# A change to a kernel

A Trainium2 kernel in raw Bass. Each change is traced through the code before it is run; then its result is given, and at the end why.

## The inputs

From the reference program:

~~~python
kernel_name = 'mk_cond_seq_d2_seqx_r2_1e7950'
~~~

The reference program's inputs, by name, type and shape:

~~~text
x: float32 [32, 128, 512]
cond_2048: float32 [32, 1024]
mask_BxS_ff1: float32 [32, 128]
mask_BxSx1_fk1: float32 [32, 128, 1]
L0_cond_norm_w: float32 [512]
L0_cond_norm_b: float32 [512]
L0_cond_q_w: float32 [512, 512]
L0_cond_q_b: float32 [512]
L0_cond_k_w: float32 [512, 512]
L0_cond_k_b: float32 [512]
L0_cond_v_w: float32 [512, 512]
L0_cond_v_b: float32 [512]
L0_cond_emb_w: float32 [1024, 1024]
L0_cond_emb_b: float32 [1024]
L0_cond_sb_norm_w: float32 [512]
L0_cond_sb_norm_b: float32 [512]
L0_cond_out_w: float32 [512, 512]
L0_cond_out_b: float32 [512]
L1_cond_ln_w: float32 [512]
L1_cond_ln_b: float32 [512]
L1_cond_Wq: float32 [512, 512]
L1_cond_bq: float32 [512]
L1_cond_Wk: float32 [512, 512]
L1_cond_bk: float32 [512]
L1_cond_Wv: float32 [512, 512]
L1_cond_bv: float32 [512]
L1_cond_W_emb: float32 [1024, 1024]
L1_cond_b_emb: float32 [1024]
L1_cond_ln2_w: float32 [512]
L1_cond_ln2_b: float32 [512]
L1_cond_W_out: float32 [512, 512]
L1_cond_b_out: float32 [512]
~~~

## The kernel

This version passes the check below. Parts that the changes do not touch are left out, as marked.

~~~python
from contextlib import ExitStack
import concourse.bass as bass
from concourse import mybir
F32 = mybir.dt.float32
F32R = mybir.dt.float32r
ALU = mybir.AluOpType
ACT = mybir.ActivationFunctionType
AX = mybir.AxisListType
P = 128
GROUP = 2
EPS = 1e-5
MASKED = -1000000.0
# ... lines 13 to 21 left out
    def __init__(self, sem, first=0):
        self.sem, self.first = sem, first
def done(stage, at):
    if at.reg is None and at.const < stage.first:
        return stage.always
    return stage.sem, (at + (1 - stage.first)).value()
# ... lines 28 to 31 left out
def build(nc, t, out):
    B, T, D = t["x"].shape
    TE = t["cond_2048"].shape[1]
    C = D // P
    KE = TE // P
    N = GROUP * P
    G = B // GROUP
    assert T == P and B % (2 * GROUP) == 0 and 4 * B == P
    layers = [
        dict(H=16, nw=t["L0_cond_norm_w"], nb=t["L0_cond_norm_b"],
             W=[t["L0_cond_q_w"], t["L0_cond_k_w"], t["L0_cond_v_w"], t["L0_cond_out_w"]],
             b=[t["L0_cond_q_b"], t["L0_cond_k_b"], t["L0_cond_v_b"], t["L0_cond_out_b"]],
             ew=t["L0_cond_emb_w"], eb=t["L0_cond_emb_b"], w2=t["L0_cond_sb_norm_w"], b2=t["L0_cond_sb_norm_b"],
             mask=t["mask_BxS_ff1"]),
        dict(H=8, nw=t["L1_cond_ln_w"], nb=t["L1_cond_ln_b"],
             W=[t["L1_cond_Wq"], t["L1_cond_Wk"], t["L1_cond_Wv"], t["L1_cond_W_out"]],
             b=[t["L1_cond_bq"], t["L1_cond_bk"], t["L1_cond_bv"], t["L1_cond_b_out"]],
             ew=t["L1_cond_W_emb"], eb=t["L1_cond_b_emb"], w2=t["L1_cond_ln2_w"], b2=t["L1_cond_ln2_b"],
             mask=t["mask_BxSx1_fk1"].rearrange("b s o -> b (s o)")),
# ... lines 51 to 54 left out
    WQ, WK, WV, WO = range(4)
    mask_bias = [nc.dram_tensor(f"mask_bias{l}", [B, P], F32, kind="Internal").ap() for l in range(2)]
    middle = nc.dram_tensor("between_layers", [B, T, D], F32, kind="Internal").ap()
    with ExitStack() as ctx:
# ... lines 59 to 70 left out
        hi = [{j: w_hi[:, p] for j, p in place[l].items()} for l in range(2)]
        lo = [{j: w_lo[:, p] for j, p in place[l].items()} for l in range(2)]
# ... lines 73 to 75 left out
        VALUE_BIAS, OUT_BIAS, QUERY_BIAS, NORM_ROWS = (0, 3), (1, 0), 2, ((2, 3), (4, 5))
# ... lines 77 to 83 left out
        pick = sb("pick", [P, 2 * B])
# ... lines 85 to 87 left out
        x_in = sb("x_in", [P, 2, D])
        xn = sb("xn", [P, 2, D])
# ... lines 90 to 106 left out
        x_res = sb("x_res", [P, 2, D])
        x_out = x_res
# ... lines 109 to 111 left out
        raw = [{j: [halves[1 + j][:, i] for i in range(2)] for j in (WQ, WK, WV)},
               {j: [halves[r][:, i] for i in range(2)] for j, r in ((WK, 1), (WV, 2), (WQ, 1), (WO, 3))}]
        raw[0][WO] = [q_t[:, 1, :].rearrange("p (c n) -> p c n", c=C // 2), v_s[:, 1]]
        cond_rows = v_s[0:B, 0].rearrange("p a b -> p (a b)")
        tanh_rows = z_s[0:B].rearrange("p a n -> p (a n)")
        silu_rows = yn[0:B].rearrange("p a n -> p (a n)")
        mask_rows = [z_a[0:B, l * P:(l + 1) * P] for l in range(2)]
        mask_tmp = [z_a[0:B, 2 * P:4 * P], th[0:B, 0:2 * P]]
# ... lines 120 to 123 left out
        emb_bias = [y_s, spare]
        emb_sum = [yn[:, 0, :], spare[:]]
        bank = [ctx.enter_context(nc.psum_tensor(f"bank{i}", [P, D], F32)) for i in range(8)]
# ... lines 127 to 135 stand in the diff
        per_seq = prob[:].rearrange("p a h n -> p (a h n)").rearrange("p (j d) -> p j d", d=D)
        k_tok = [per_seq[:, b, :] for b in range(GROUP)]
# ... lines 138 to 147 left out
        consts = sem("consts")
        Stage.always = (consts, 1)
        cond_in, cond_act, cond_pe, cond_dve = (sem(f"cond_{n}") for n in ("in", "act", "pe", "dve"))
        mask_in, mask_cut, mask_saved, mask_pe, mask_ready = (
# ... lines 152 to 159 left out
        qcol_in, kcol_in, late_in, out_in = (sem(n) for n in ("qcol_in", "kcol_in", "late_in", "out_in"))
# ... lines 161 to 164 left out
        w_split = [[sem(f"w_split{l}{j}") for j in range(4)] for l in range(2)]
        SPLITS = [{j: 1 + ((l, j) == (0, WQ)) for j in range(4)} for l in range(2)]
# ... lines 167 to 169 left out
        s = stages("stats aggr rstd_a rstd_b neg_mean xn_full xn_turned xt_high xt_low "
                   "ka_pe kb_pe ka_out kb_out v_pe v_add v_mask mask_now qk_pe pv "
                   "y_norm stats2 aggr2 rstd2_a rstd2_b neg_mean2 yn_full h_pe z_a_full z_full tanh_full s_full "
                   "s_high s_low o_pe o_out res_full y_pe")
        s |= stages("pa_pe pb_pe pa_out pb_out masked0 masked1 masked2 masked3 neg0 neg1 neg2 neg3 "
                    "exp0 exp1 exp2 exp3 rec pt_pe0 pt_pe1 pt_pe2 pt_pe3 pt_out0 pt_out1 pt_out2 pt_out3 pv_out")
        s |= stages("kt_pe kt_out qt_out att_out kmax0 kmax1 kexp0 kexp1 krec q_pe q_add qmax qsub qexp qsum qrec", B)
        s |= stages("xn_centred xn_scaled", GROUP)
        for n in ("x_in_full", "res_in", "stored", "mask_row_in"):
            s[n] = [Stage(sem(f"{n}{b}")) for b in range(GROUP)]
        s["mask_pair_in"] = Stage(sem("mask_pair_in"), B)
        src = [t["x"], middle]
        dst = [middle, out]
        def pair(i):
            return At(None, i * GROUP) if 0 <= i < 2 * G else None
# ... lines 185 to 189 left out
        def loop(eng, step, first, last, recount=None):
# ... lines 191 to 200 left out
        LAST0 = At(None, B - 1)
# ... lines 202 to 205 left out
        def sequence(dram, at):
            if at.reg is None:
                return dram[at.const]
            return dram[bass.ds(at.value(), 1)].rearrange("o t d -> (o t) d")
# ... lines 210 to 218 left out
        def _(sp):
# ... lines 220 to 225 left out
            def load_wide(l, j, row, signal):
                load_row(layers[l]["b"][j], row, signal)
            def load_weight(l, j):
                rows = layers[l]["W"][j].rearrange("(i c p) n -> i p c n", i=2, p=P)
                for i in range(2):
                    sp.dma_start(raw[l][j][i], rows[i]).then_inc(weight_in(l, j, i)[0], 16)
# ... lines 232 to 240 left out
            def load_x(l, n, b):
                if l == 1 and n.reg is None:
                    sp.wait_ge(*landed(s["stored"], n + (-B), b))
                if n.reg is not None or n.const >= GROUP:
                    sp.wait_ge(*done(s["xn_full"], n + (b - 2)))
                    sp.wait_ge(*done(s["stats"], n + (b - 2)))
                sp.dma_start(x_in[:, b, :], sequence(src[l], n + (b - B * l))).then_inc(s["x_in_full"][b].sem, 16)
            def load_front(l, n):
                for b in range(GROUP):
                    load_x(l, n, b)
            def load_mask(f, b):
                sp.wait_ge(mask_saved, 16)
# ... lines 253 to 256 left out
            def load_mask_pair(f):
                sp.wait_ge(*done(s["kb_out"], f + (-GROUP)))
                at = f + (-B)
                flat = mask_bias[1].rearrange("(o b) p -> o (b p)", o=1)
                row = (flat[:, at.const * P:at.const * P + N] if at.reg is None
                       else flat[:, bass.ds(at.value() * P, N)])
                sp.dma_start(mask_pair[:], row.broadcast_to([P, N])).then_inc(s["mask_pair_in"].sem, 16)
            def load_back(l, k, b):
                sp.wait_ge(*landed(s["stored"], k + (-GROUP), b))
                sp.dma_start(x_res[:, b, :], sequence(src[l], k + (b - B * l))).then_inc(s["res_in"][b].sem, 16)
            def store(l, at, b, buf=x_out):
                sp.wait_ge(*done(s["o_out"], at))
                sp.dma_start(sequence(dst[l], at + (-B * l)), buf[:, b, :]).then_inc(s["stored"][b].sem, 16)
            def start():
                load_front(0, pair(0))
                load_weight(0, WQ)
                load_weight(0, WK)
                load_col(0, QB, WQ, qcol_in)
                load_weight(0, WV)
                sp.dma_start(cond_rows, t["cond_2048"]).then_inc(cond_in, 16)
                load_col(0, KB, WK, kcol_in)
                load_front(0, pair(1))
                for l in range(2):
                    sp.dma_start(mask_rows[l], layers[l]["mask"]).then_inc(mask_in, 16)
                load_weight(0, WO)
                load_emb(0, range(4))
                load_emb_bias(0, par_in[0])
                load_wide(0, WV, VALUE_BIAS[0], par_in[0])
                for j in (WQ, WK):
                    sp.wait_ge(w_split[0][j], SPLITS[0][j])
                    load_emb(0, (4 + 2 * j, 5 + 2 * j))
                load_wide(0, WO, OUT_BIAS[0], par_in[0])
# ... lines 289 to 291 left out
                sp.dma_start(mask_bias[0], mask_tmp[0][:, P:2 * P]).then_inc(mask_saved, 16)
# ... lines 293 to 296 left out
                for i, name in ((W2, "w2"), (B2, "b2"), (KB, WK)):
                    load_col(1, i, name, par_in[1])
                sp.wait_ge(mask_cut, 4)
                sp.dma_start(mask_bias[1], mask_tmp[1][:, P:2 * P]).then_inc(mask_saved, 16)
                load_emb_bias(1, eb1_in)
            def step0(i, n, f, k, late, slot):
                load_front(1 if i == G - 2 else 0, n)
                load_back(0, k, 0)
                if i == 0:
                    load_back(0, k, 1)
# ... lines 307 to 309 left out
                if late:
                    store(0, late, 1)
                if i != 0:
                    load_back(0, k, 1)
                load_mask(f, 1)
                if i == 0:
# ... lines 316 to 336 stand in the diff
                load_mask_pair(n)
                sp.wait_ge(*done(s["v_add"], LAST0))
# ... lines 339 to 347 stand in the diff
                else:
                    store(1, late + (-1), 0)
                    load_back(1, k, 0)
                    store(1, late, 1)
                load_back(1, k, 1)
# ... lines 353 to 361 stand in the diff
            steps(sp, step0, (0,))
            loop(sp, step0, *LOOPS[0])
# ... lines 364 to 373 left out
        def _(pool):
# ... lines 375 to 381 left out
            pool.tensor_tensor(pick[:], ident[:, 0:2 * B], ident[:, 2 * B:4 * B], ALU.add).then_inc(consts, 1)
            def rsqrt(b, which, mv, a_in, rs, nm, at, dst_free):
# ... lines 384 to 390 left out
                pool.wait_ge(*done(s[rs], at))
                pool.wait_ge(*done(s[nm], at))
# ... lines 393 to 404 stand in the diff
                w, bias = (wide[:, row, :] for row in NORM_ROWS[l])
                row = xn[:, b, :]
                pool.wait_ge(*done(s["xn_centred"], n + (b - 1)))
                pool.nop(nofuse=True)
                pool.tensor_scalar(row, x_in[:, b, :], mean, scale, ALU.add, ALU.mult).then_inc(s["xn_centred"].sem, 1)
# ... lines 410 to 413 left out
                pool.wait_ge(*done(s["xn_full"], n + (b - 1)))
                pool.tensor_tensor(row, row, bias, ALU.add).then_inc(s["xn_full"].sem, 1)
# ... lines 416 to 418 left out
            def v_mask(f, slot, b):
                at = f + b
                now = mask_col[:, at.const:at.const + 1] if at.reg is None else mask_col[:, bass.ds(at.value(), 1)]
# ... lines 422 to 424 left out
                pool.wait_ge(*done(s["v_add"], at))
# ... lines 426 to 428 left out
            def add_shift(k, b):
                pool.wait_ge(*done(s["z_a_full"], k + b))
                pool.wait_ge(*done(s["s_full"], k + (b - 2)))
# ... lines 432 to 438 stand in the diff
                    pool.wait_ge(*done(s["stats"], k + b))
                pool.tensor_tensor(buf[:, b, :], buf[:, b, :], wide[:, OUT_BIAS[l], :], ALU.add
                                   ).then_inc(s["res_full"].sem, 1)
# ... lines 442 to 448 stand in the diff
                pool.wait_ge(warm, 1)
                pool.wait_ge(mask_ready, 1)
                for b in range(GROUP):
                    v_mask(pair(0), 0, b)
            def step0(i, n, f, k, late, slot):
# ... lines 454 to 458 left out
                residual(0, k, 0)
                norm1(1 if i in (G - 2, G - 1) else 0, n, 1)
                norm2(k, 0)
                residual(0, k, 1)
                v_mask(f, slot, 0)
                if i == 0:
                    pool.wait_ge(film_dve, 3)
# ... lines 466 to 476 stand in the diff
                norm2(k, 0)
                v_mask(f, slot, 0)
                norm2(k, 1)
                if i == G:
                    pool.wait_ge(out_in, 16)
                residual(1, k, 0)
# ... lines 483 to 499 stand in the diff
            steps(pool, step0, (G - 3, G - 2, G - 1))
            steps(pool, step1, (G, G + 1))
# ... lines 502 to 504 left out
        def _(act):
# ... lines 506 to 509 left out
            act.wait_ge(consts, 1)
# ... lines 511 to 514 left out
            def high_part(l, j, some=range(C)):
                if l == 1:
                    act.wait_ge(*done(s[{WK: "pb_pe", WV: "kb_pe", WQ: "v_pe", WO: "o_pe"}[j]], LAST0))
                for c in some:
                    act.wait_ge(*weight_in(l, j, c // 2))
                    a = raw[l][j][c // 2][:, c % 2]
                    act.activation(hi[l][j][:, c], a, ACT.Copy, scale=0.5 if j == WO else 1.0).then_inc(w_high[l][j], 1)
            def xt_high(n, slot, b):
                act.wait_ge(*done(s["xn_turned"], n + b))
                act.activation(xt_hi[:, slot, :, b * P:(b + 1) * P], chunks(bank[FIRST["X"][b]][:]), ACT.Copy
                               ).then_inc(s["xt_high"].sem, 1)
            def q_out(f, slot, pair):
                act.wait_ge(*done(s["pa_pe" if pair == 0 else "pb_pe"], f))
                act.wait_ge(*done(s["qk_pe"], f + (-GROUP - 1)))
                from_bank = bank[FIRST["Q"][pair]][:].rearrange("p (c n) -> p c n", c=2)
# ... lines 530 to 561 left out
            def film1(k, b, bk=SECOND):
                at = k + (b - B)
                act.wait_ge(*done(s["h_pe"], k + b))
                act.wait_ge(*done(s["s_full"], k + (b - 2)))
                for c in range(C):
                    scale, shift = (film_ab[:, 1, i, c, at.const:at.const + 1] if at.reg is None
                                    else film_ab[:, 1, i, c, bass.ds(at.value(), 1)] for i in range(2))
                    last = act.activation(z_s[:, b, c * P:(c + 1) * P], bank[bk["H"][b]][:, c * P:(c + 1) * P],
                                          ACT.Identity, bias=shift, scale=scale)
                last.then_inc(s["z_full"].sem, 1)
            def tanh(k, b):
                act.wait_ge(*done(s["z_full"], k + b))
                act.wait_ge(*done(s["s_low"], k + (b - 1)))
                act.wait_ge(*done(s["s_high"], k + (b - 1)))
                act.activation(th[:], z_s[:, b, :], ACT.Tanh, scale=0.5).then_inc(s["tanh_full"].sem, 1)
# ... lines 577 to 588 left out
            def q_exps(f, slot, b):
                act.wait_ge(*done(s["qsub"], f + b))
                v = q_exp[:, slot, b, :]
                act.activation(v, v, ACT.Exp).then_inc(s["qexp"].sem, 1)
            def kt_out(k, b, bk=SECOND):
                act.wait_ge(*done(s["kt_pe"], k + b))
                act.wait_ge(*done(s["pv"], k + (b - GROUP)))
                act.activation(k_tok[b], bank[bk["KT"][b]][:], ACT.Copy).then_inc(s["kt_out"].sem, 1)
            def qt_out(k, b, bk=SECOND):
                act.wait_ge(*done(s["qk_pe"], k + b))
                act.wait_ge(*done(s["y_pe"], k + (b - GROUP)))
                act.activation(q_feat[b], bank[bk["QT"][b]][:], ACT.Copy).then_inc(s["qt_out"].sem, 1)
# ... lines 601 to 620 left out
            def step0(i, n, f, k, late, slot):
# ... lines 622 to 627 left out
                if i == 0:
                    act.wait_ge(w_split[0][WO], 1)
# ... lines 630 to 646 left out
                if i == G - 2:
                    high_part(1, WK, (0, 1))
                prob_turned(k, 1, (2, 3))
                if i == G - 2:
                    high_part(1, WK, (2, 3))
                y_t_out(k, 1)
                if i == 0:
                    act.wait_ge(mask_saved, 32)
                tanh(k, 0)
# ... lines 656 to 658 left out
                if i == G - 2:
                    high_part(1, WV)
            def step_mixed(i, n, f, k, late, slot):
                tanh(late + (-1), 1)
# ... lines 663 to 665 left out
                prob_turned(k, 0, (0,))
                exps(k, 0, (2,))
# ... lines 668 to 673 stand in the diff
                y_t_out(k, 0)
# ... lines 675 to 683 stand in the diff
                xt_high(n, 1 - slot, 1)
                s_high(k, 0)
                k_exps(f, slot, 0)
                k_exps(f, slot, 1)
                q_exps(f, slot, 0)
                q_exps(f, slot, 1)
            def step1(i, n, f, k, late, slot):
                kt_out(k, 0)
                if i == G:
                    tanh(late + (-1), 1)
                qt_out(k, 0)
                kt_out(k, 1)
                if i != G:
                    q_exps(k, 1 - slot, 1)
                s_high(late + (-1), 1)
                qt_out(k, 1)
                k_exps(f, slot, 0)
                k_exps(f, slot, 1)
                if i == G:
                    high_part(1, WO)
                    act.wait_ge(film_dve, 6)
                film1(k, 0)
                tanh(k, 0)
                q_exps(f, slot, 0)
                s_high(k, 0)
                film1(k, 1)
                xt_high(n, 1 - slot, 0)
                xt_high(n, 1 - slot, 1)
                tanh(k, 1)
            def drain(k, f):
                kt_out(k, 0)
                qt_out(k, 0)
                kt_out(k, 1)
                q_exps(k, 0, 1)
                s_high(k + (-GROUP), 1)
                qt_out(k, 1)
# ... lines 720 to 735 stand in the diff
                    tanh(f, b)
                    s_high(f, b)
# ... lines 738 to 746 left out
        def _(dve):
            dve.wait_ge(consts, 1)
# ... lines 749 to 754 left out
            def low_part(l, j, some=range(C)):
                for c in some:
                    dve.wait_ge(w_high[l][j], c + 1)
                    last = dve.scalar_tensor_tensor(out=lo[l][j][:, c], in0=raw[l][j][c // 2][:, c % 2],
                                                    scalar=0.5 if j == WO else 1.0,
                                                    in1=hi[l][j][:, c].bitcast(F32), op0=ALU.mult, op1=ALU.subtract)
                if C - 1 in some:
                    last.then_inc(w_split[l][j], 1)
            def embed_sum(l, part, b):
# ... lines 764 to 773 left out
                dve.tensor_tensor(emb_sum[l][0:2 * B], bank[b][0:2 * B, :], emb_bias[l][0:2 * B, :], ALU.add
                                  ).then_inc(emb_dve, 1)
                dve.tensor_copy(emb_sum[l][2 * B:4 * B], bank[b][2 * B:4 * B, :]).then_inc(emb_dve, 1)
            def film(l, b):
                per_col = lambda i: col[:, l, i, :].rearrange("p (c o) -> p c o", o=1).broadcast_to([P, C, B])
# ... lines 779 to 786 left out
            def moments(which, b, src_ap, st, ag, at):
# ... lines 788 to 790 left out
                dve.wait_ge(*done(s["xn_full" if which == 0 else "yn_full"], at + (-2)))
# ... lines 792 to 796 left out
            def first_norm(b):
# ... lines 798 to 808 left out
                dve.scalar_tensor_tensor(out=row, in0=row, scalar=v[:, 9:10], in1=bias, op0=ALU.mult, op1=ALU.add
                                         ).then_inc(s["xn_full"].sem, 1)
            def xt_low(n, slot, b):
                dve.wait_ge(*done(s["xt_high"], n + b))
                hs = xt_hi[:, slot, :, b * P:(b + 1) * P]
                dve.tensor_tensor(xt_lo[:, slot, :, b * P:(b + 1) * P], chunks(bank[FIRST["X"][b]][:]), hs.bitcast(F32),
                                  ALU.subtract).then_inc(s["xt_low"].sem, 1)
            def softmax(k, b, some):
                if 0 in some:
                    dve.wait_ge(*landed(s["mask_row_in"], k, b))
                row = mask_row[:, b, :].rearrange("p (o n) -> p o n", o=1).broadcast_to([P, HC0, P])
                for c in some:
                    heads = slice(HC0 * c, HC0 * (c + 1))
                    dve.wait_ge(*done(s["qk_pe"], k + b))
                    dve.wait_ge(*done(s[f"pt_pe{c}"], k + (b - 2)))
                    dve.tensor_tensor(prob[:, b, heads, :], bank[c][:].rearrange("p (r n) -> p r n", r=HC0), row,
                                      ALU.add).then_inc(s[f"masked{c}"].sem, 1)
                    dve.wait_ge(*done(s[f"masked{c}"], k + b))
                    dve.tensor_reduce(neg_max[:, b, heads], prob[:, b, heads, :], AX.X, ALU.max, negate=True
                                      ).then_inc(s[f"neg{c}"].sem, 1)
# ... lines 829 to 832 left out
            def v_add(l, bk, f, slot, b):
                dve.wait_ge(*done(s["v_pe"], f + b))
                dve.wait_ge(*done(s["pv"], f + (b - 2 * GROUP)))
                dve.tensor_tensor(v_s[:, slot, b, :], bank[bk["V"][b]][:], wide[:, VALUE_BIAS[l], :], ALU.add
                                  ).then_inc(s["v_add"].sem, 1)
            def y_norm(l, k, kslot, b, bk=SECOND):
                dve.wait_ge(*done(s["y_pe"], k + b))
                dve.wait_ge(*done(s["stats2"], k + (b - 1)))
                dve.wait_ge(*done(s["yn_full"], k + (b - 1)))
                if l == 0:
                    dve.wait_ge(*done(s["rec"], k + b))
                    yb, h, rc = bank[FIRST["Y"][b]], H0, rec0[:, b, :]
                else:
                    dve.wait_ge(*done(s["qrec"], k + b))
                    yb, h, rc = bank[bk["Y"][b]], H1, q_rec[:, kslot, b, :]
                hv = lambda ap: ap.rearrange("p (h e) -> p h e", h=h)
                dve.tensor_tensor(hv(y_s[:]), hv(yb[:]),
                                  rc.rearrange("p (h o) -> p h o", o=1).broadcast_to([P, h, D // h]),
                                  ALU.mult).then_inc(s["y_norm"].sem, 1)
                dve.wait_ge(*done(s["y_norm"], k + b))
                moments(1, b, y_s[:], "stats2", "aggr2", k + b)
# ... lines 854 to 856 left out
                dve.tensor_tensor(chunks(z_a[:]), chunks(bank[FIRST["H"][b]][:]), film_of(0, 0, k + b),
                                  ALU.mult).then_inc(s["z_a_full"].sem, 1)
            def silu(k, b):
                dve.wait_ge(*done(s["tanh_full"], k + b))
                dve.wait_ge(*done(s["s_high"], k + (b - 1)))
                dve.wait_ge(*done(s["s_low"], k + (b - 1)))
                dve.scalar_tensor_tensor(out=s_s[:], in0=th[:], scalar=1.0, in1=z_s[:, b, :],
                                         op0=ALU.add, op1=ALU.mult).then_inc(s["s_full"].sem, 1)
            def s_low_part(k, b):
                dve.wait_ge(*done(s["s_high"], k + b))
                dve.wait_ge(*done(s["o_pe"], k + (b - 2)))
                dve.tensor_tensor(s_lo[:, b, :], s_s[:], s_hi[:, b, :].bitcast(F32), ALU.subtract
                                  ).then_inc(s["s_low"].sem, 1)
            def output(bk, at, b, buf=x_res):
                dve.wait_ge(*done(s["o_pe"], at + b))
                dve.wait_ge(*done(s["res_full"], at + b))
                dve.tensor_tensor(buf[:, b, :], bank[bk["O"][b]][:], buf[:, b, :], ALU.add
                                  ).then_inc(s["o_out"].sem, 1)
            def k_soft(f, slot, pair):
                if pair == 0:
                    dve.wait_ge(s["mask_pair_in"].sem, (f + (-B)).value() * (16 // GROUP) + 16)
                out = s["ka_out" if pair == 0 else "kb_out"]
                dve.wait_ge(*done(s["ka_pe" if pair == 0 else "kb_pe"], f))
                dve.wait_ge(*done(s["qk_pe"], f + (-GROUP - 1)))
                from_bank = bank[SECOND["K"][pair]][:].rearrange("p (c n) -> p c n", c=2)
                kv = chunks(k_exp[:, slot, :])
                for j in range(2):
                    c = 2 * pair + j
                    last = dve.scalar_tensor_tensor(out=kv[:, c, :], in0=from_bank[:, j, :], scalar=col[:, 1, KB, c:c + 1],
                                                    in1=mask_pair[:], op0=ALU.add, op1=ALU.add)
                last.then_inc(out.sem, GROUP)
                dve.wait_ge(*done(out, f))
                dve.wait_ge(*done(s[f"kexp{pair}"], f + (-GROUP)))
                dve.tensor_reduce(k_max[:, pair, :], k_exp[:, slot, pair * D:(pair + 1) * D].rearrange("p (g n) -> p g n", n=P),
                                  AX.X, ALU.max, negate=True).then_inc(s[f"kmax{pair}"].sem, GROUP)
# ... lines 892 to 897 left out
            def q_add(bk, f, b):
                dve.wait_ge(*done(s["q_pe"], f + b))
                dve.wait_ge(*done(s["qsub"], f + (b - 1)))
                dve.tensor_tensor(q_tmp[:], bank[bk["Q"][b]][:], wide[:, QUERY_BIAS, :], ALU.add).then_inc(s["q_add"].sem, 1)
            def q_soft(f, slot, b):
# ... lines 903 to 908 left out
                dve.tensor_tensor(q_exp[:, slot, b, :].rearrange("p (h e) -> p h e", h=H1), qv,
                                  q_max[:].rearrange("p (h o) -> p h o", o=1).broadcast_to([P, H1, DH1]),
                                  ALU.subtract).then_inc(s["qsub"].sem, 1)
            def q_sums(f, slot, b):
                dve.wait_ge(*done(s["qexp"], f + b))
                dve.wait_ge(*done(s["qrec"], f + (b - 1)))
                dve.tensor_reduce(q_sum[:], q_exp[:, slot, b, :].rearrange("p (h e) -> p h e", h=H1), AX.X, ALU.add
                                  ).then_inc(s["qsum"].sem, 1)
                dve.wait_ge(*done(s["qsum"], f + b))
                dve.wait_ge(*done(s["y_norm"], f + (b - 2 * GROUP)))
                dve.reciprocal(q_rec[:, slot, b, :], q_sum[:]).then_inc(s["qrec"].sem, 1)
# ... lines 920 to 926 left out
                    last = dve.tensor_tensor(chunks(kv_blocks[b])[q2, :, q2], chunks(bank[bk["KV"][b]][:])[q2, :, q2],
                                             rc.broadcast_to([DH1, C, DH1]), ALU.mult)
                last.then_inc(s["att_out"].sem, 1)
            def start():
# ... lines 931 to 948 left out
                dve.tensor_copy(mask_col[:], bank[4][:, 0:2 * B]).then_inc(mask_ready, 1)
# ... lines 950 to 954 left out
                v_add(0, FIRST, f, 0, 0)
                cut_mask(1)
                v_add(0, FIRST, f, 0, 1)
# ... lines 958 to 960 left out
            def step0(i, n, f, k, late, slot):
                if late:
                    film_scale(late + (-1), 1)
                softmax(k, 0, (0, 1))
                if i == 0:
                    film(0, 5)
                if late:
                    silu(late + (-1), 1)
                softmax(k, 0, (2,))
                if late:
                    s_low_part(late + (-1), 1)
                softmax(k, 0, (3,))
                stats1(n, 0)
                softmax(k, 1, (0, 1, 2))
                if late:
                    output(FIRST, late + (-1), 1)
                if i == 0:
                    embed_sum(1, 0, 6)
                softmax(k, 1, (3,))
                stats1(n, 1)
                sums_inverse(k, 0)
                y_norm(0, k, 1 - slot, 0)
                sums_inverse(k, 1)
                v_add(0, FIRST, f, slot, 0)
                if i == 0:
                    embed_sum(1, 1, 6)
                if i == 0:
                    dve.wait_ge(mask_saved, 16)
                    dve.wait_ge(film_dve, 3)
                film_scale(k, 0)
                if i == G - 2:
                    low_part(1, WK, (0, 1))
                silu(k, 0)
                y_norm(0, k, 1 - slot, 1)
                s_low_part(k, 0)
                xt_low(n, 1 - slot, 0)
                xt_low(n, 1 - slot, 1)
# ... lines 998 to 1004 stand in the diff
            def step_mixed(i, n, f, k, late, slot):
                film_scale(late + (-1), 1)
                softmax(k, 0, (0, 1))
                silu(late + (-1), 1)
                softmax(k, 0, (2,))
                s_low_part(late + (-1), 1)
# ... lines 1011 to 1030 stand in the diff
                xt_low(n, 1 - slot, 0)
                xt_low(n, 1 - slot, 1)
                q_add(MIXED, f, 0)
                q_soft(f, slot, 0)
                output(FIRST, k, 0)
# ... lines 1036 to 1038 left out
            def step1(i, n, f, k, late, slot):
                if i == G:
                    film_scale(late + (-1), 1)
                    silu(late + (-1), 1)
                    s_low_part(late + (-1), 1)
                    dve.wait_ge(zeroed, 1)
                else:
                    output(SECOND, late + (-1), 0)
                stats1(n, 0)
                q_sums(k, 1 - slot, 0)
                q_sums(k, 1 - slot, 1)
                kv_out(k, 1 - slot, 0)
                k_soft(f, slot, 0)
                stats1(n, 1)
                output(LAST_OUT if i == G else SECOND, late + (-1), 1)
                k_soft(f, slot, 1)
                y_norm(1, k, 1 - slot, 0)
                kv_out(k, 1 - slot, 1)
                v_add(1, SECOND, f, slot, 0)
                y_norm(1, k, 1 - slot, 1)
                k_inverse(f, slot)
                if i == G:
                    low_part(1, WO)
                q_add(SECOND, f, 0)
                q_soft(f, slot, 0)
                silu(k, 0)
                v_add(1, SECOND, f, slot, 1)
                s_low_part(k, 0)
                q_add(SECOND, f, 1)
                xt_low(n, 1 - slot, 0)
                xt_low(n, 1 - slot, 1)
                q_soft(f, slot, 1)
# ... lines 1071 to 1081 stand in the diff
                v_add(1, DRAIN, f, 1, 0)
                y_norm(1, k, 0, 1)
# ... lines 1084 to 1108 stand in the diff
            start()
            steps(dve, step0, (0,))
            loop(dve, step0, *LOOPS[0])
# ... lines 1112 to 1117 left out
        def _(pe):
# ... lines 1119 to 1128 left out
            def need(l, j):
                pe.wait_ge(w_split[l][j], SPLITS[l][j])
            def embed(l, some, b, sums):
                claim(b, times(emb_dve, sums))
                pe.wait_ge(cond_dve, 2)
                for k in some:
                    ring = len(emb_in[l])
                    pe.wait_ge(emb_in[l][k % ring], 16 * (k // ring + 1))
                    for h in range(2):
                        q = (2 * (k % 2) + h) * B
                        last = pe.matmul(bank[b][q:q + B, :], silu_cond[:, k, :], emb_w[l][k][:, h * D:(h + 1) * D],
                                         start=(k - some[0] < 2), stop=(some[-1] - k < 2), tile_position=(0, q))
                    last.then_inc(emb_pe, 1)
            def film(l, b):
                claim(b, times(film_dve, 3 * (l + 1)))
                pe.wait_ge(emb_dve, EMB_SUMS[2 * l])
                for k in range(2 * C):
                    last = pe.matmul(bank[b][:, k * B:(k + 1) * B], emb_sum[l][:, (k % C) * P:(k % C + 1) * P],
                                     pick[:, (k // C) * B:(k // C + 1) * B], start=True, stop=True)
                last.then_inc(film_pe, 1)
            def turn(n, b):
                claim(FIRST["X"][b], (s["xt_low"], n + b))
                pe.wait_ge(*done(s["xn_full"], n + b))
                for c in range(C):
                    last = pe.transpose(bank[FIRST["X"][b]][:, c * P:(c + 1) * P], xn[:, b, c * P:(c + 1) * P], ident[:])
                last.then_inc(s["xn_turned"].sem, 1)
# ... lines 1155 to 1178 left out
            def first_queries(f):
                pe.wait_ge(w_high[0][WQ], C)
# ... lines 1181 to 1249 left out
            def turn_yn(l, k, b, bk=SECOND):
                to = (FIRST, bk)[l]["H"][b]
                claim(to, (s["z_full" if l else "z_a_full"], k + b))
                pe.wait_ge(*done(s["yn_full"], k + b))
                for c in range(C):
                    last = pe.transpose(bank[to][:, c * P:(c + 1) * P], yn[:, b, c * P:(c + 1) * P], ident[:])
                last.then_inc(s["h_pe"].sem, 1)
            def output(l, bk, at, b):
                to = bk["O"][b]
                claim(to, (s["o_out"], at + b))
                pe.wait_ge(*done(s["s_low"], at + b))
                for kc in range(C):
                    last = three(bank[to][:], s_hi[:, b, kc * P:(kc + 1) * P], s_lo[:, b, kc * P:(kc + 1) * P],
                                 hi[l][WO][:, kc, :], lo[l][WO][:, kc, :], kc == 0, kc == C - 1)
                last.then_inc(s["o_pe"].sem, 1)
# ... lines 1265 to 1273 left out
            def turn_q(k, kslot, b, bk=SECOND):
                to = bk["QT"][b]
                claim(to, (s["qt_out"], k + b))
                pe.wait_ge(*done(s["qexp"], k + b))
                for c in range(C):
                    last = pe.transpose(bank[to][:, c * P:(c + 1) * P], q_exp[:, kslot, b, c * P:(c + 1) * P], ident[:])
                last.then_inc(s["qk_pe"].sem, 1)
# ... lines 1281 to 1292 left out
            def query(k, b, bk=SECOND):
# ... lines 1294 to 1296 left out
                pe.wait_ge(*done(s["qt_out"], k + b))
# ... lines 1298 to 1301 left out
            def start():
# ... lines 1303 to 1308 left out
                pe.wait_ge(consts, 1)
# ... lines 1310 to 1368 left out
            def step_mixed(i, n, f, k, late, slot):
# ... lines 1370 to 1385 left out
                turn_yn(0, k, 0)
# ... lines 1387 to 1390 left out
                need(1, WQ)
                queries1(MIXED, f, slot, 0)
                output(0, FIRST, k, 0)
                turn_yn(0, k, 1)
                queries1(MIXED, f, slot, 1)
            def step1(i, n, f, k, late, slot):
                turn_k(k, 1 - slot, 0)
                turn_q(k, 1 - slot, 0)
# ... lines 1399 to 1401 left out
                if i != G:
                    output(1, SECOND, late + (-1), 0)
                keys(1, f, slot, 0)
                turn_q(k, 1 - slot, 1)
                keys_values(k, 1 - slot, 0)
                if i == G:
                    output(0, LAST_OUT, late + (-1), 1)
                else:
                    output(1, SECOND, late + (-1), 1)
# ... lines 1411 to 1413 left out
                values(1, SECOND, f, slot, 0)
                query(k, 1)
                queries1(SECOND, f, slot, 0)
                turn_yn(1, k, 0)
                values(1, SECOND, f, slot, 1)
                queries1(SECOND, f, slot, 1)
                turn_yn(1, k, 1)
                turn(n, 0)
                turn(n, 1)
            def drain(k, f):
# ... lines 1424 to 1430 stand in the diff
                keys(1, f, 1, 1)
                query(k, 0)
                keys_values(k, 0, 1)
# ... lines 1434 to 1456 stand in the diff
            steps(pe, step0, (0,))
            loop(pe, step0, *LOOPS[0], recount)
# ... lines 1459 to 1479 left out
~~~

## The check

Each version is built for the chip and then run in the instruction-level simulator with its race detector on. The run must end, and the outputs must be finite and agree with the reference within bounds. A version can fail by a data race, a semaphore race, a deadlock, NaN or inf, wrong values, a read of memory that it has not written, or a refusal by the build. The simulator fills memory that was never written with NaN and refuses most reads of bytes that still belong to an earlier tile.

## Change 1, to the kernel above

~~~diff
--- before.py
+++ after.py
@@ -127,9 +127,9 @@
         FIRST = dict(X=(0, 1), PT=(4, 5), Q=(6, 7), K=(0, 1), V=(3, 4), PV=(7, 7), Y=(2, 2), H=(6, 7), O=(5, 6))
         SECOND = dict(X=(0, 1), K=(6, 7), V=(0, 6), Q=(2, 4), KT=(2, 4), QT=(3, 3), KV=(4, 4), Y=(5, 1), H=(3, 7), O=(5, 1))
         MIXED = FIRST | dict(K=(6, 7), V=(0, 1), Q=(3, 4))
-        LATE = dict(O=(5, 3))
-        LATER = dict(O=(6, 3))
-        DRAIN = SECOND | dict(V=(0, 6), Q=(2, 2), KT=(4, 5), QT=(1, 0), KV=(4, 5), Y=(2, 1), H=(0, 4), O=(5, 7))
+        LATE = dict(O=(1, 2))
+        LATER = SECOND | dict(H=(5, 7), O=(5, 6))
+        DRAIN = SECOND | dict(V=(0, 3), Q=(2, 4), KT=(6, 7), QT=(2, 4), KV=(0, 3), Y=(6, 0), H=(3, 4), O=(7, 0))
         LAST_OUT = dict(O=(None, 1))
         k_exp = q_t
         q_exp = room[:, 0, :].rearrange("p (s b d) -> p s b d", s=2, b=GROUP)
@@ -316,21 +316,21 @@
                     for j in range(4):
                         sp.wait_ge(emb_pe, KE + j + 1)
                         load_emb(1, (4 + j,))
+                if i == G - 2:
+                    load_front(1, pair(G + 1))
+                    sp.wait_ge(mask_saved, 32)
+                    load_mask_pair(n)
+                    sp.wait_ge(w_split[1][WK], 1)
+                    load_weight(1, WQ)
+                    sp.wait_ge(*done(s["xn_full"], LAST0))
+                    load_wide(1, WV, VALUE_BIAS[1], late_in)
+                    load_wide(1, WQ, QUERY_BIAS, late_in)
                 store(0, k, 0)
                 if i == 0:
                     sp.wait_ge(emb_pe, 2 * KE)
                     load_weight(1, WK)
                     load_weight(1, WV)
-                if i == G - 2:
-                    sp.wait_ge(mask_saved, 32)
-                    load_mask_pair(n)
-                    sp.wait_ge(*done(s["xn_full"], LAST0))
-                    load_wide(1, WV, VALUE_BIAS[1], late_in)
-                    load_wide(1, WQ, QUERY_BIAS, late_in)
-                    sp.wait_ge(w_split[1][WK], 1)
-                    load_weight(1, WQ)
             def step_mixed(i, n, f, k, late, slot):
-                load_front(1, n)
                 load_back(0, k, 0)
                 store(0, late, 1)
                 load_back(0, k, 1)
@@ -339,9 +339,11 @@
                 load_wide(1, WO, OUT_BIAS[1], out_in)
                 sp.wait_ge(*done(s["pv"], LAST0))
                 load_weight(1, WO)
+                load_front(1, pair(G + 2))
                 store(0, k, 0)
             def step1(i, n, f, k, late, slot):
-                load_front(1, n)
+                if i != G:
+                    load_front(1, n)
                 if i == G:
                     load_back(1, k, 0)
                     store(0, late, 1)
@@ -353,9 +355,9 @@
                 load_mask_pair(n)
             def drain(k, f):
                 for b in range(GROUP):
-                    store(1, k + (b - GROUP), b)
-                    load_back(1, k, b)
-                for at, buf in ((k, x_out), (f, x_in)):
+                    sp.wait_ge(*done(s["xn_turned"], f + b))
+                    sp.dma_start(xn[:, b, :], sequence(middle, k + (b - B))).then_inc(s["res_in"][b].sem, 16)
+                for at, buf in ((k + (-GROUP), x_out), (k, xn), (f, x_in)):
                     for b in range(GROUP):
                         store(1, at + b, b, buf)
             start()
@@ -393,12 +395,13 @@
                 pool.wait_ge(*done(s[dst_free], at + (-2)))
                 pool.nop(nofuse=True)
                 return v[:, 10:11], v[:, 9:10]
-            def low_part(l, j, some):
+            def low_part(l, j, some, last):
                 for c in some:
                     pool.wait_ge(w_high[l][j], c + 1)
-                    last = pool.tensor_tensor(lo[l][j][:, c], raw[l][j][c // 2][:, c % 2], hi[l][j][:, c].bitcast(F32),
-                                              ALU.subtract)
-                last.then_inc(w_split[l][j], 1)
+                    low = pool.tensor_tensor(lo[l][j][:, c], raw[l][j][c // 2][:, c % 2], hi[l][j][:, c].bitcast(F32),
+                                             ALU.subtract)
+                if last:
+                    low.then_inc(w_split[l][j], 1)
             def norm1(l, n, b):
                 pool.wait_ge(*landed(s["x_in_full"], n, b))
                 mean, scale = rsqrt(b, 0, "aggr", "rstd_a", "rstd_b", "neg_mean", n + b, "xn_turned")
@@ -432,7 +435,7 @@
                 pool.tensor_tensor(chunks(z_s[:, b, :]), chunks(z_a[:]), film_of(0, 1, k + b), ALU.add
                                    ).then_inc(s["z_full"].sem, 1)
             def residual(l, k, b, buf=x_res):
-                if buf is x_res:
+                if buf is not x_in:
                     pool.wait_ge(*landed(s["res_in"], k, b))
                 else:
                     pool.wait_ge(*done(s["xn_full"], k + b))
@@ -442,7 +445,7 @@
             def start():
                 for b in range(GROUP):
                     rsqrt(b, 0, "aggr", "rstd_a", "rstd_b", "neg_mean", pair(0) + b, "xn_turned")
-                low_part(0, WQ, (0, 1))
+                low_part(0, WQ, (0, 1), True)
                 pool.wait_ge(row_out, 2)
                 for b in range(GROUP):
                     norm1(0, pair(1), b)
@@ -466,11 +469,15 @@
                 add_shift(k, 0)
                 norm2(k, 1)
                 v_mask(f, slot, 1)
+                if i == G - 2:
+                    low_part(1, WV, (0, 1), False)
                 if i == G - 1:
                     for g in range(2):
                         pool.wait_ge(*done(s[f"pt_pe{g}"], LAST0))
                     pool.memset(per_seq[:, 2 * GROUP:3 * GROUP, :], 0.0).then_inc(zeroed, 1)
                 add_shift(k, 1)
+                if i == G - 2:
+                    low_part(1, WV, (2, 3), True)
             def step1(i, n, f, k, late, slot):
                 norm1(1, n, 0)
                 norm1(1, n, 1)
@@ -483,17 +490,16 @@
                 residual(1, k, 1)
                 v_mask(f, slot, 1)
             def drain(k, f):
-                residual(1, k, 0)
                 norm2(k, 0)
                 v_mask(f, 1, 0)
                 norm2(k, 1)
-                residual(1, k, 1)
+                residual(1, k, 0, xn)
+                residual(1, k, 1, xn)
                 v_mask(f, 1, 1)
                 residual(1, f, 0, x_in)
                 residual(1, f, 1, x_in)
                 norm2(f, 0)
                 norm2(f, 1)
-            pool.wait_ge(consts, 1)
             start()
             steps(pool, step0, (0,))
             loop(pool, step0, *LOOPS[0])
@@ -668,6 +674,7 @@
                 prob_turned(k, 0, (1,))
                 exps(k, 0, (3,))
                 prob_turned(k, 0, (2,))
+                high_part(1, WQ, (0, 1))
                 exps(k, 1, (0,))
                 prob_turned(k, 0, (3,))
                 exps(k, 1, (1,))
@@ -675,9 +682,9 @@
                 prob_turned(k, 1, (0,))
                 exps(k, 1, (2,))
                 prob_turned(k, 1, (1,))
+                high_part(1, WQ, (2, 3))
                 exps(k, 1, (3,))
                 prob_turned(k, 1, (2, 3))
-                high_part(1, WQ)
                 y_t_out(k, 1)
                 tanh(k, 0)
                 xt_high(n, 1 - slot, 0)
@@ -720,16 +727,16 @@
                 k_exps(f, 1, 0)
                 k_exps(f, 1, 1)
                 q_exps(f, 1, 0)
-                film1(k, 0)
-                tanh(k, 0)
                 kt_out(f, 0, DRAIN)
                 kt_out(f, 1, DRAIN)
+                q_exps(f, 1, 1)
+                qt_out(f, 0, DRAIN)
+                film1(k, 0, LATER)
+                tanh(k, 0)
+                qt_out(f, 1, DRAIN)
                 s_high(k, 0)
-                film1(k, 1)
-                qt_out(f, 0, DRAIN)
+                film1(k, 1, LATER)
                 tanh(k, 1)
-                q_exps(f, 1, 1)
-                qt_out(f, 1, DRAIN)
                 s_high(k, 1)
                 for b in range(GROUP):
                     film1(f, b, DRAIN)
@@ -998,7 +1005,6 @@
                 v_add(0, FIRST, f, slot, 1)
                 if i == G - 2:
                     low_part(1, WK, (2, 3))
-                    low_part(1, WV)
                 output(FIRST, k, 0)
                 if i == 0:
                     film(1, 6)
@@ -1011,20 +1017,22 @@
                 softmax(k, 0, (3,))
                 dve.wait_ge(par_in[1], PARS[1])
                 k_soft(f, slot, 0)
+                k_soft(f, slot, 1)
+                softmax(k, 1, (0, 1))
                 stats1(n, 0)
-                softmax(k, 1, (0, 1, 2))
+                softmax(k, 1, (2,))
                 output(FIRST, late + (-1), 1)
                 softmax(k, 1, (3,))
-                k_soft(f, slot, 1)
                 stats1(n, 1)
                 sums_inverse(k, 0)
+                low_part(1, WQ, (0, 1))
                 y_norm(0, k, 1 - slot, 0)
                 sums_inverse(k, 1)
                 dve.wait_ge(late_in, 32)
                 v_add(1, MIXED, f, slot, 0)
                 v_add(1, MIXED, f, slot, 1)
+                low_part(1, WQ, (2, 3))
                 film_scale(k, 0)
-                low_part(1, WQ)
                 silu(k, 0)
                 y_norm(0, k, 1 - slot, 1)
                 s_low_part(k, 0)
@@ -1071,11 +1079,10 @@
                 silu(k, 1)
                 s_low_part(k, 1)
             def drain(k, f):
-                output(LATE, k + (-GROUP), 0)
                 q_sums(k, 0, 0)
                 q_sums(k, 0, 1)
+                k_soft(f, 1, 0)
                 kv_out(k, 0, 0)
-                k_soft(f, 1, 0)
                 k_soft(f, 1, 1)
                 y_norm(1, k, 0, 0)
                 kv_out(k, 0, 1)
@@ -1084,25 +1091,26 @@
                 k_inverse(f, 1)
                 q_add(DRAIN, f, 0)
                 q_soft(f, 1, 0)
-                output(LATE, k + (-GROUP), 1)
+                v_add(1, DRAIN, f, 1, 1)
                 q_sums(f, 1, 0)
-                v_add(1, DRAIN, f, 1, 1)
-                silu(k, 0)
-                s_low_part(k, 0)
                 q_add(DRAIN, f, 1)
                 q_soft(f, 1, 1)
                 kv_out(f, 1, 0, DRAIN)
                 kv_out(f, 1, 1, DRAIN)
+                q_sums(f, 1, 1)
+                output(LATE, k + (-GROUP), 0)
+                silu(k, 0)
+                s_low_part(k, 0)
                 y_norm(1, f, 1, 0, DRAIN)
+                y_norm(1, f, 1, 1, DRAIN)
                 silu(k, 1)
+                output(LATE, k + (-GROUP), 1)
                 s_low_part(k, 1)
-                q_sums(f, 1, 1)
-                y_norm(1, f, 1, 1, DRAIN)
-                output(LATER, k, 0)
                 silu(f, 0)
+                output(LATER, k, 0, xn)
                 s_low_part(f, 0)
-                output(LATER, k, 1)
                 silu(f, 1)
+                output(LATER, k, 1, xn)
                 s_low_part(f, 1)
                 output(DRAIN, f, 0, x_in)
                 output(DRAIN, f, 1, x_in)
@@ -1424,7 +1432,6 @@
                 turn_k(k, 0, 0)
                 turn_q(k, 0, 0)
                 turn_k(k, 0, 1)
-                output(1, LATE, k + (-GROUP), 0)
                 keys(1, f, 1, 0)
                 turn_q(k, 0, 1)
                 keys_values(k, 0, 0)
@@ -1434,23 +1441,24 @@
                 values(1, DRAIN, f, 1, 0)
                 query(k, 1)
                 queries1(DRAIN, f, 1, 0)
-                output(1, LATE, k + (-GROUP), 1)
                 values(1, DRAIN, f, 1, 1)
-                turn_yn(1, k, 0)
                 turn_k(f, 1, 0, DRAIN)
                 turn_k(f, 1, 1, DRAIN)
                 queries1(DRAIN, f, 1, 1)
-                turn_yn(1, k, 1)
-                turn_q(f, 1, 0, DRAIN)
                 keys_values(f, 1, 0, DRAIN)
                 keys_values(f, 1, 1, DRAIN)
+                turn_yn(1, k, 0, LATER)
+                turn_q(f, 1, 0, DRAIN)
+                output(1, LATE, k + (-GROUP), 0)
+                turn_q(f, 1, 1, DRAIN)
                 query(f, 0, DRAIN)
-                turn_q(f, 1, 1, DRAIN)
+                turn_yn(1, k, 1, LATER)
                 query(f, 1, DRAIN)
+                output(1, LATE, k + (-GROUP), 1)
+                turn_yn(1, f, 0, DRAIN)
                 output(1, LATER, k, 0)
-                turn_yn(1, f, 0, DRAIN)
+                turn_yn(1, f, 1, DRAIN)
                 output(1, LATER, k, 1)
-                turn_yn(1, f, 1, DRAIN)
                 output(1, DRAIN, f, 0)
                 output(1, DRAIN, f, 1)
             start()
~~~

### Trace

1. Hunks in order.
- Bank maps: LATE O becomes (1,2). LATER gains H=(5,7), O=(5,6). DRAIN gets new V, Q, KT, QT, KV, Y, H and O.
- SP: in step 14 (G=16, i=G-2) `load_front(1, pair(G+1))` and the late loads go before `store(0, k, 0)`. `load_front(1, pair(G+2))` goes at the end of step_mixed, and step1 skips it at i=G.
- SP drain: k's residual loads go into `xn` instead of `x_res`, on the same `res_in`.
- Pool: low_part gains a `last` flag and takes over layer-1 WV, residual accepts `xn`, drain is reordered, and a `consts` wait goes.
- ACT: high_part(1, WQ) is split in two, and drain is reordered.
- DVE: low_part(1, WV) goes, WQ is split, k_soft moves, and drain is reordered.
- PE: drain is reordered.

2. Early `load_front`. B=32, so pair(17) is 34,35. `load_x` waits for stored 2,3, then `xn_full` and `stats` of 32,33. Pool's `norm1(1 ..., n, 1)` and DVE's `stats1(n, 1)` of step 14 supply these, and neither needs the later `store(0, k, 0)`. The load of 36,37 waits in the same way on 34,35, made in step 15. Step1 at G skips the load, so each pair loads once. `x_in_full[b]` has one DMA in flight, because both readers finish before the next is issued.

3. Late weights. `load_weight(1, WQ)` writes halves[1], shared with raw layer-1 WK. `sp.wait_ge(w_split[1][WK], 1)` still precedes it, and DVE's WK split comes after ACT's WK high part through `w_high`. Wide rows 2 and 3 are rewritten only after `xn_full` LAST0. The mask load's visible conditions, `mask_saved` 32 and `kb_out` 30, remain.

4. Pool's WV split. The first call passes False and the second True, so `w_split[1][WV]` gets one increment, equal to SPLITS[1][WV]=1. Layer-0 WQ still gets Pool's increment. Pool waits `w_high[1][WV]` to c+1, and ACT wrote that after `kb_pe` LAST0. Could Pool block ACT? ACT's visible work before the WV high part is tanh(k,0) and xt/s work, while `add_shift(k,1)` serves the next step's tanh. Pool was already waiting there for DVE's `film_scale(late + (-1), 1)`. All operands are in SBUF, and Pool already runs the same subtract for layer-0 WQ, so Pool may execute it.

5. WQ split. ACT writes chunks 0,1 then 2,3, and DVE follows through `w_high`. With C=4 only the second call has `C - 1 in some`, giving one increment. PE's `need(1, WQ)` expects 1. The weight DMA was issued in step 14 and needs no step-15 ACT result.

6. DVE's mixed step moves `k_soft(f, slot, 1)` ahead of `softmax(k, 1, (0, 1))`. PE's placement of the second keys group is among the left-out mixed lines, so this order cannot be settled here.

7. Removed Pool `consts` wait. Pool's first helper calls wait `done(s[dst_free], at + (-2))`. For at=0 that is `Stage.always = (consts, 1)`, so the wait is still executed.

8. Drain, k=60, f=62, k-2=58. Could the new order block?
- PE `turn_yn(1, 60, 0, LATER)` takes bank 5 after y_norm(60). Pool's first drain item is norm2(60,0).
- `turn_q(62,0)` takes bank 2 after q_add(62). ACT runs q_exps(62,1) before qt_out, so `turn_q(62,1)` has its input.
- Queries 62,63 take banks 6 and 0 after kt_out and att_out.
- LATE banks 1 and 2 follow y_norm(61) and qt_out(62).
- turn_yn(62), turn_yn(63) take banks 3 and 4 after att_out(63) and qt_out(63).
- LATER outputs take 5 and 6 after z_full(60) and y_norm(62).

No cycle shows among the printed lines, given that `claim` waits for the bank's last reader.

9. `xn` as a residual buffer. `sp.wait_ge(*done(s["xn_turned"], f + b))` follows the transposes of xn, and f is the last pair, so no norm1 rewrites it. Pool waits `res_in` before adding, DVE's `output(LATER, k, b, xn)` waits `res_full`, and the store waits `o_out`. The names `k, xn` agree on all three engines, so the bytes are ordered provided the semaphore itself is sound.

10. Which waits went with the old `load_back(1, k, b)`? Its line was `sp.wait_ge(*landed(s["stored"], k + (-GROUP), b))`. Stored 58 implied o_out 58, then res_full 58, then Pool's wait on `res_in` for 58. The old DMA for 60 therefore could not start before DMA 58 had landed and been consumed. The replacement waits only for `xn_turned` 62,63, yet still does `.then_inc(s["res_in"][b].sem, 16)`.

11. Does `xn_turned` 62 order DMA 58? The last step1 has k=58, f=60, n=62.
- SP issues `load_back(1, 58, 0)` and `(1, 58, 1)`, then load_mask_pair(62), which waits on kb_out 60, DVE's k_soft(60).
- PE ends with turn_yn(58,1), turn(62,0), turn(62,1). These need yn_full 59 and bank releases by v_add(60,0) and y_norm(59).
- Pool's order is norm1(62), norm2(58,0), v_mask(60,0), norm2(58,1), and only then `residual(1, k, 0)`, `residual(1, k, 1)`, the waiters on `res_in` for 58.
- DVE before y_norm(59) uses residuals 56 and 57 only.

PE can finish turn(62,*) while Pool still waits for DMA 59. No printed path makes SP know that 59 landed.

12. Values. Per b, loads for 0,2,...,58 make 30 DMAs, so Pool waits 30*16=480 for item 58. With 59 and 61 both in flight, the count starts at 464 and either DMA's engine increments can carry it to 480. The Trainium skill's DMA page says completion is not FIFO per issuing engine, and that two DMAs in flight sharing a semaphore can satisfy a wait with the later one's increments. SP issuing both gives no order.

13. Is one in-flight DMA per slot kept elsewhere? `x_in_full` waits for consumption, `mask_pair_in` waits for kb_out, and earlier `res_in` loads wait for stored. The drain load of 61 drops this. In time DMA 59 probably lands early, so values may well be right, but nothing orders it.

14. Weighing. The main fault is the drain load on `res_in`: Pool's wait for 59 can be met by increments of either DMA, a semaphore race that a detector should report whatever the timing. The unseen mixed PE order is a lesser doubt. The forecast is a semaphore race at the drain's residual load.

Verdict before the run: it fails with a semaphore race (chance of passing: 30 in 100).

### Result

The version failed with a semaphore race.

~~~text
SemaphoreRace: SP (I-511) increments semaphore 250:res_in1 from 480 to 496 and is not ordered after Pool (I-1572)'s wait for it >= 480, which can be met by SP (I-499) (incremented it to 480) and also by this update: on hardware the wait may pass after either.
~~~

## Trying a fix

Steps 10 to 12 found this. I-511 is SP's drain load of item 61 on `res_in1`, 480 to 496; I-499 loads item 59; I-1572 is Pool's wait for 59. A repair must order each drain load after Pool's wait, which `res_full` of item 58 or 59 shows.

~~~diff
--- before.py
+++ after.py
@@ -357,4 +357,5 @@
                 for b in range(GROUP):
                     sp.wait_ge(*done(s["xn_turned"], f + b))
+                    sp.wait_ge(*done(s["res_full"], k + (b - GROUP)))
                     sp.dma_start(xn[:, b, :], sequence(middle, k + (b - B))).then_inc(s["res_in"][b].sem, 16)
                 for at, buf in ((k + (-GROUP), x_out), (k, xn), (f, x_in)):
~~~

Pool raises `res_full` for 58 and 59 only after its `res_in` waits, so both drain loads become ordered after them. Those residuals stand in the last `step1` and need only loads SP has already issued, so no cycle appears in the printed lines. The counts and buffers stay as they were. The remaining risk is a second fault in the reordered drain or in left-out mixed-step lines, which the first message may have hidden. Chance of passing: 80 in 100.

The patched version passed the check.

The pass confirms that one SP wait per slot closes the race and that the rest of change 1, drain order included, is sound in the simulator; the patched version was not run on a chip. The patch cures the fault. It gives up the overlap of each drain load with Pool's residual addition two items earlier, while `xn` and the late stores stay. The sentence that a repair must order each drain load after Pool's wait was too strict: ordering it after the completion increments of the previous load on that semaphore, which Pool's wait counts, would also be enough.

## Why change 1 failed

The Trainium skill's DMA page gives the rule: two DMAs in flight that share a semaphore can satisfy a wait early. Before the change, `landed(s["stored"], k + (-GROUP), b)` protected these lines, because that store follows `o_out`, which follows `res_full`, which follows Pool's wait. `xn_turned` shows only that `xn` is free.

A chip is exposed too: Pool could add the bias to `x_res` rows that have not landed. How often is not run.

The trace in hindsight. Steps 10 to 12 decided it: they listed the wait that left with `load_back(1, k, b)` and showed that `xn_turned` does not cover Pool's `res_in` wait. The trace worked the count of 480 on item 58; the message names item 59 on b=1, with the same count.

Step 6 rested on left-out PE lines, step 4 partly on left-out ACT lines, and step 8 on the left-out `claim`. The patched version keeps all three arrangements and passes, so in the simulator the order of `k_soft(f, slot, 1)`, Pool's WV split and the drain's bank order are settled as sound. Step 13's remark that the data would probably land early was not tested by either run.

To carry over. When a load is redirected to a new buffer but keeps its completion semaphore, check that its new wait still orders it after the earlier wait on that semaphore, or after all the completion increments which that wait counts, and does not merely show that the new destination is free.
